# Raw Bass first version of the fused layernorm, FP8-rounded MLP gate and decayed linear attention kernel: overlaid SBUF scopes, hand-placed semaphores, runtime loops

A Trainium2 kernel in raw Bass, reviewed for correctness before it was run.

## The reference

~~~python
import numpy as np
import jax
import jax.numpy as jnp
def _softmax(x, axis=-1):
    return jax.nn.softmax(x, axis=axis)
def _gelu(x):
    return jax.nn.gelu(x, approximate=True)
def _silu(x):
    return jax.nn.silu(x)
def _sigmoid(x):
    return jax.nn.sigmoid(x)
def _layernorm(x, axis=-1, eps=1e-05):
    m = jnp.mean(x, axis=axis, keepdims=True)
    v = jnp.var(x, axis=axis, keepdims=True)
    return (x - m) / jnp.sqrt(v + eps)
def _scatter_add(tgt, idx, src, axis=0):
    return tgt.at[idx].add(src)
def _segment_sum(src, seg, n):
    return jax.ops.segment_sum(src, seg, n)
kernel_name = 'mk_recurrent_d1_jaxref_r4_699e76'
def setup_inputs(seed: int=0):
    np.random.seed(seed)
    _w = jnp.asarray
    def _L0_attn_setup():
        import jax, jax.numpy as jnp
        import numpy as np
        B, S, D = (2, 1024, 512)
        H, HKV, DH = (16, 4, 128)
        CHUNK = 64
        GROUPS = H // HKV
        def _alibi_slopes(n_heads):
            i = jnp.arange(1, n_heads + 1, dtype=jnp.float32)
            return jnp.exp2(-8.0 * i / n_heads)
        def _rope(x):
            s, d = (x.shape[2], x.shape[3])
            inv_freq = 1.0 / 10000.0 ** (jnp.arange(0, d, 2, dtype=jnp.float32) / d)
            freqs = jnp.arange(s, dtype=jnp.float32)[:, None] * inv_freq[None, :]
            cos = jnp.concatenate([jnp.cos(freqs), jnp.cos(freqs)], axis=-1)
            sin = jnp.concatenate([jnp.sin(freqs), jnp.sin(freqs)], axis=-1)
            x1, x2 = (x[..., :d // 2], x[..., d // 2:])
            rot = jnp.concatenate([-x2, x1], axis=-1)
            return x * cos[None, None] + rot * sin[None, None]
        def _lightning_attn(q, k, v):
            b, h, s, dh = q.shape
            nc = s // CHUNK
            lam = _alibi_slopes(h)
            r = jnp.arange(CHUNK, dtype=jnp.float32)
            diff = r[:, None] - r[None, :]
            diag = jnp.where(diff >= 0, jnp.exp(-lam[:, None, None] * diff), 0.0)
            q_dec = jnp.exp(-lam[:, None] * (r + 1.0))
            k_dec = jnp.exp(-lam[:, None] * (CHUNK - 1.0 - r))
            blk = jnp.exp(-lam * CHUNK)
            qc = q.reshape(b, h, nc, CHUNK, dh).transpose(2, 0, 1, 3, 4)
            kc = k.reshape(b, h, nc, CHUNK, dh).transpose(2, 0, 1, 3, 4)
            vc = v.reshape(b, h, nc, CHUNK, dh).transpose(2, 0, 1, 3, 4)
            def step(kv, inp):
                qi, ki, vi = inp
                scores = jnp.einsum('bhid,bhjd->bhij', qi, ki) * diag[None]
                o_intra = jnp.einsum('bhij,bhje->bhie', scores, vi)
                o_inter = jnp.einsum('bhid,bhde->bhie', qi * q_dec[None, :, :, None], kv)
                kv = blk[None, :, None, None] * kv + jnp.einsum('bhjd,bhje->bhde', ki * k_dec[None, :, :, None], vi)
                return (kv, o_intra + o_inter)
            kv0 = jnp.zeros((b, h, dh, dh), q.dtype)
            _, o = jax.lax.scan(step, kv0, (qc, kc, vc))
            return o.transpose(1, 2, 0, 3, 4).reshape(b, h, s, dh)
        key = jax.random.key(seed)
        ks = jax.random.split(key, 5)
        sc = 0.02
        return {'x': jax.random.normal(ks[0], (B, S, D), jnp.float32), 'wq': jax.random.normal(ks[1], (H * DH, D), jnp.float32) * sc, 'wk': jax.random.normal(ks[2], (HKV * DH, D), jnp.float32) * sc, 'wv': jax.random.normal(ks[3], (HKV * DH, D), jnp.float32) * sc, 'wo': jax.random.normal(ks[4], (D, H * DH), jnp.float32) * sc}
    _L0_attn_in = _L0_attn_setup()
    def _L0_ffn_setup():
        import jax, jax.numpy as jnp
        import numpy as np
        B, S, H, I = (1, 64, 512, 1536)
        def _quantized_matmul(x, w, scale):
            wq = w.astype(jnp.float8_e4m3fn).astype(x.dtype)
            y = jnp.einsum('bsi,io->bso', x, wq)
            return y * scale
        key = jax.random.key(seed)
        ks = jax.random.split(key, 7)
        return {'x': jax.random.normal(ks[0], (B, S, H), dtype=jnp.float32), 'gate_w': jax.random.normal(ks[1], (H, I), dtype=jnp.float32) * 0.02, 'up_w': jax.random.normal(ks[2], (H, I), dtype=jnp.float32) * 0.02, 'down_w': jax.random.normal(ks[3], (I, H), dtype=jnp.float32) * 0.02, 'gate_scale': jax.random.uniform(ks[4], (I,), dtype=jnp.float32, minval=0.5, maxval=1.5), 'up_scale': jax.random.uniform(ks[5], (I,), dtype=jnp.float32, minval=0.5, maxval=1.5), 'down_scale': jax.random.uniform(ks[6], (H,), dtype=jnp.float32, minval=0.5, maxval=1.5)}
    _L0_ffn_in = _L0_ffn_setup()
    _d = {'L0_attn_x': _L0_attn_in['x'], 'L0_attn_wq': _L0_attn_in['wq'], 'L0_attn_wk': _L0_attn_in['wk'], 'L0_attn_wv': _L0_attn_in['wv'], 'L0_attn_wo': _L0_attn_in['wo'], 'L0_ffn_gate_w': _L0_ffn_in['gate_w'], 'L0_ffn_up_w': _L0_ffn_in['up_w'], 'L0_ffn_down_w': _L0_ffn_in['down_w'], 'L0_ffn_gate_scale': _L0_ffn_in['gate_scale'], 'L0_ffn_up_scale': _L0_ffn_in['up_scale'], 'L0_ffn_down_scale': _L0_ffn_in['down_scale']}
    _x0 = _d['L0_attn_x']
    _d['L0_attn_x'] = jax.random.normal(jax.random.fold_in(jax.random.key(seed), 1), (4, 512, 512), dtype=_x0.dtype)
    del _x0
    return _d
def reference(L0_attn_x, L0_attn_wq, L0_attn_wk, L0_attn_wv, L0_attn_wo, L0_ffn_gate_w, L0_ffn_up_w, L0_ffn_down_w, L0_ffn_gate_scale, L0_ffn_up_scale, L0_ffn_down_scale):
    def _L0_attn_ref(x, wq, wk, wv, wo):
        import jax, jax.numpy as jnp
        import numpy as np
        B, S, D = (2, 1024, 512)
        H, HKV, DH = (16, 4, 128)
        CHUNK = 64
        GROUPS = H // HKV
        def _alibi_slopes(n_heads):
            i = jnp.arange(1, n_heads + 1, dtype=jnp.float32)
            return jnp.exp2(-8.0 * i / n_heads)
        def _rope(x):
            s, d = (x.shape[2], x.shape[3])
            inv_freq = 1.0 / 10000.0 ** (jnp.arange(0, d, 2, dtype=jnp.float32) / d)
            freqs = jnp.arange(s, dtype=jnp.float32)[:, None] * inv_freq[None, :]
            cos = jnp.concatenate([jnp.cos(freqs), jnp.cos(freqs)], axis=-1)
            sin = jnp.concatenate([jnp.sin(freqs), jnp.sin(freqs)], axis=-1)
            x1, x2 = (x[..., :d // 2], x[..., d // 2:])
            rot = jnp.concatenate([-x2, x1], axis=-1)
            return x * cos[None, None] + rot * sin[None, None]
        def _lightning_attn(q, k, v):
            b, h, s, dh = q.shape
            nc = s // CHUNK
            lam = _alibi_slopes(h)
            r = jnp.arange(CHUNK, dtype=jnp.float32)
            diff = r[:, None] - r[None, :]
            diag = jnp.where(diff >= 0, jnp.exp(-lam[:, None, None] * diff), 0.0)
            q_dec = jnp.exp(-lam[:, None] * (r + 1.0))
            k_dec = jnp.exp(-lam[:, None] * (CHUNK - 1.0 - r))
            blk = jnp.exp(-lam * CHUNK)
            qc = q.reshape(b, h, nc, CHUNK, dh).transpose(2, 0, 1, 3, 4)
            kc = k.reshape(b, h, nc, CHUNK, dh).transpose(2, 0, 1, 3, 4)
            vc = v.reshape(b, h, nc, CHUNK, dh).transpose(2, 0, 1, 3, 4)
            def step(kv, inp):
                qi, ki, vi = inp
                scores = jnp.einsum('bhid,bhjd->bhij', qi, ki) * diag[None]
                o_intra = jnp.einsum('bhij,bhje->bhie', scores, vi)
                o_inter = jnp.einsum('bhid,bhde->bhie', qi * q_dec[None, :, :, None], kv)
                kv = blk[None, :, None, None] * kv + jnp.einsum('bhjd,bhje->bhde', ki * k_dec[None, :, :, None], vi)
                return (kv, o_intra + o_inter)
            kv0 = jnp.zeros((b, h, dh, dh), q.dtype)
            _, o = jax.lax.scan(step, kv0, (qc, kc, vc))
            return o.transpose(1, 2, 0, 3, 4).reshape(b, h, s, dh)
        b, s, _ = x.shape
        q = jnp.einsum('bsd,ed->bse', x, wq).reshape(b, s, H, DH).transpose(0, 2, 1, 3)
        k = jnp.einsum('bsd,ed->bse', x, wk).reshape(b, s, HKV, DH).transpose(0, 2, 1, 3)
        v = jnp.einsum('bsd,ed->bse', x, wv).reshape(b, s, HKV, DH).transpose(0, 2, 1, 3)
        q = _rope(q)
        k = _rope(k)
        k = jnp.repeat(k, GROUPS, axis=1)
        v = jnp.repeat(v, GROUPS, axis=1)
        o = _lightning_attn(q, k, v)
        o = o.transpose(0, 2, 1, 3).reshape(b, s, H * DH)
        return jnp.einsum('bse,de->bsd', o, wo)
    def _L0_ffn_ref(x, gate_w, up_w, down_w, gate_scale, up_scale, down_scale):
        import jax, jax.numpy as jnp
        import numpy as np
        B, S, H, I = (1, 64, 512, 1536)
        def _quantized_matmul(x, w, scale):
            wq = w.astype(jnp.float8_e4m3fn).astype(x.dtype)
            y = jnp.einsum('bsi,io->bso', x, wq)
            return y * scale
        gate = jax.nn.silu(_quantized_matmul(x, gate_w, gate_scale))
        up = _quantized_matmul(x, up_w, up_scale)
        fuse = gate * up
        return _quantized_matmul(fuse, down_w, down_scale)
    x = L0_attn_x
    xn = _layernorm(x, axis=-1)
    s = _L0_attn_ref(xn, L0_attn_wq, L0_attn_wk, L0_attn_wv, L0_attn_wo)
    g = _silu(_L0_ffn_ref(xn, L0_ffn_gate_w, L0_ffn_up_w, L0_ffn_down_w, L0_ffn_gate_scale, L0_ffn_up_scale, L0_ffn_down_scale))
    x = x + s * g
    return x
_drawn_inputs = setup_inputs
def setup_inputs(seed=0):
    import zlib
    import numpy as np
    out = dict(_drawn_inputs(seed))
    spreads = {}
    factors = {}
    for name, (base, spread) in spreads.items():
        noise = np.random.default_rng([zlib.crc32(name.encode()), seed]).standard_normal(out[name].shape)
        drawn = base * np.exp(spread * noise) if base else spread * noise
        out[name] = jnp.asarray(drawn.astype(out[name].dtype))
    for name, factor in factors.items():
        out[name] = (out[name] * factor).astype(out[name].dtype)
    return out
~~~

## The kernel

A first version; none has passed the check yet.

The kernel computes `x + attention(ln(x)) * silu(mlp(ln(x)))` in one launch. It normalises and transposes x, rounds the MLP weights to FP8 precision with a magic-number add, and runs the gated MLP for all four batches. It then reuses the same SBUF for a per-group attention pipeline. Matmul operands are split into float32r high and low parts for accuracy. Semaphores pipeline the five engines, and the normalised activations and the gates are spilled to DRAM and reloaded.

~~~python
from contextlib import ExitStack
import concourse.bass as bass
from concourse import mybir
F32 = mybir.dt.float32
F32R = mybir.dt.float32r
I32 = mybir.dt.int32
ALU = mybir.AluOpType
ACT = mybir.ActivationFunctionType
P = 128
NB, S, D = 4, 512, 512
H, HKV, DH = 16, 4, 128
FF = 1536
EPS = 1e-5
KT = D // P
TT = S // P
MT = FF // P
NG = HKV
HG = H // HKV
PT = 2 + HG
ROT = DH // 2
BLOCKS = [(i, j) for i in range(TT) for j in range(i + 1)]
NBL = len(BLOCKS)
LAST = [max(t for t, (i, _) in enumerate(BLOCKS) if i == q) for q in range(TT)]
LAG = 3
SRING = 4
TRING = 3
QK = 1 + HG
EXP_MASK = 0x7F800000
F8_SCALE = 1.5 * 2.0**20
F8_FLOOR = 1.5 * 2.0**14
def attention_mlp_kernel(nc, x_nat, x_t, attn_w, out_w, mlp_w, scales, rope_tab, decay_tab, ident_in, out):
    ctx = ExitStack()
    with ctx:
        sem = lambda name: ctx.enter_context(nc.semaphore(name))
        def sb(name, shape, dt=F32, scope=ctx):
            return scope.enter_context(nc.sbuf_tensor(name, shape, dt))
        xn_dram = nc.dram_tensor("xn_split", (NB, P, 2, KT, S), F32, kind="Internal").ap()
        g_dram = nc.dram_tensor("mlp_gate", (KT, P, NB * S), F32, kind="Internal").ap()
        ident = sb("ident", [P, P])
        xn0 = sb("xn0", [P, 2, KT, S], F32R)
        stage = sb("stage", [P, PT * KT * P])
        base = nc.sbuf_base
        early = ExitStack()
        x_sb = sb("x_sb", [P, 2, TT, D], scope=early)
        xn_sb = sb("xn_sb", [P, 2, D], scope=early)
        magic = sb("magic", [P, 3 * KT * P], scope=early)
        nc_top_early = nc.sbuf_base
        early.close()
        aw = sb("aw", [P, 2, PT, KT, P], F32R)
        pad = nc_top_early - nc.sbuf_base
        if pad > 0:
            sb("pad", [P, pad // 4])
        mlp = ExitStack()
        xn123 = sb("xn123", [P, NB - 1, 2, KT, S], F32R, scope=mlp)
        gu_w = sb("gu_w", [P, MT, 3, KT, P], F32R, scope=mlp)
        sg = sb("sg", [P, 2, S], scope=mlp)
        fz = sb("fz", [P, 2, S], scope=mlp)
        fsplit = sb("fsplit", [P, 3, 2, S], F32R, scope=mlp)
        gout = sb("gout", [P, 2, S], scope=mlp)
        scale_sb = sb("scale_sb", [P, 2 * MT + KT], scope=mlp)
        stats = sb("stats", [P, TT, 6], scope=mlp)
        mv = sb("mv", [P, TT, 2], scope=mlp)
        rs = sb("rs", [P, 6, TT], scope=mlp)
        rstd = sb("rstd", [P, NB, TT], scope=mlp)
        nmr = sb("nmr", [P, NB, TT], scope=mlp)
        mlp.close()
        q_r = sb("q_r", [P, 2, HG, S], F32R)
        k_r = sb("k_r", [P, 2, S], F32R)
        v_r = sb("v_r", [P, 2, TT, DH], F32R)
        rot1 = sb("rot1", [P, 2, S])
        rot2 = sb("rot2", [P, 2, S])
        vt_sb = sb("vt_sb", [P, S])
        rope = sb("rope", [P, 2, S])
        ow = sb("ow", [P, 2, HG, D], F32R)
        o_r = sb("o_r", [P, 2, HG, S], F32R)
        s_sb = sb("s_sb", [P, TRING, HG, P])
        s_r = sb("s_r", [P, SRING, 2, HG, P], F32R)
        decay = sb("decay", [P, TT, HG, P])
        acc = sb("acc", [P, NB, KT, S])
        fin_in = sb("fin_in", [P, 2, 2, S])
        fin = sb("fin", [P, 2, S])
        bank = [ctx.enter_context(nc.psum_tensor(f"bank{i}", [P, 512], F32)) for i in range(8)]
        down_ps = bank[0:4]
        gu_ps = bank[4:7]
        ln_ps = bank[7]
        sc_ps = bank[0:3]
        o_ps = [bank[3], bank[6]]
        proj_ps = bank[4:6]
        vt_ps = bank[7]
        def xn_tb(tb, part, k):
            if isinstance(tb, int) and tb == 0:
                return xn0[:, part, k, :]
            return xn123[:, tb - 1, part, k, :]
        x_in = [sem("x_in0"), sem("x_in1")]; w_in = [sem("w_in0"), sem("w_in1")]; const_in = sem("const_in"); ident_sem = sem("ident_sem")
        stats_d = sem("stats_d"); var_d = sem("var_d"); pow_c = sem("pow_c"); pow_d = sem("pow_d"); newton = sem("newton")
        rstd_d = sem("rstd_d")
        normed = sem("normed"); ln_t = sem("ln_t"); ln_hi = sem("ln_hi"); ln_lo = sem("ln_lo")
        k_exp = sem("k_exp"); k_made = sem("k_made"); k_added = sem("k_added"); w_ready = sem("w_ready")
        gu_done = sem("gu_done"); silu_d = sem("silu_d"); f_d = sem("f_d"); f_hi = sem("f_hi"); f_lo = sem("f_lo")
        down_d = sem("down_d"); gate_d = sem("gate_d"); gate_out = [sem("gate_out0"), sem("gate_out1")]; xn_out = sem("xn_out")
        aw_in = sem("aw_in"); aw_hi = sem("aw_hi"); aw_lo = sem("aw_lo")
        ow_in = sem("ow_in"); ow_hi = sem("ow_hi"); ow_lo = sem("ow_lo")
        rope_in = sem("rope_in"); decay_in = sem("decay_in"); xn_in = sem("xn_in")
        zeroed = sem("zeroed")
        proj_d = sem("proj_d"); rot_d = sem("rot_d"); qk_sum = sem("qk_sum"); qk_hi = sem("qk_hi"); qk_lo = sem("qk_lo")
        vt_copied = sem("vt_copied"); vt_d = sem("vt_d"); v_hi = sem("v_hi"); v_lo = sem("v_lo")
        score_d = sem("score_d"); decayed = sem("decayed"); s_hi = sem("s_hi"); s_lo = sem("s_lo")
        pv_d = sem("pv_d"); o_hi = sem("o_hi"); o_lo = sem("o_lo")
        out_d = sem("out_d"); acc_d = sem("acc_d")
        fin_ld = [sem("fin_ld0"), sem("fin_ld1")]; fin_p = sem("fin_p"); fin_d = sem("fin_d"); stored = [sem("stored0"), sem("stored1")]
        block = ctx.enter_context(nc.Block())
        def run_steps(eng, group_start, step):
            with eng.Fori(0, NG - 1) as g:
                group_start(g)
                with eng.Fori(0, NB - 1) as b:
                    step(g * NB + b, g, b, b + 1, False, False, False)
                step(g * NB + (NB - 1), g, NB - 1, 0, True, False, False)
            g = NG - 1
            group_start(g)
            with eng.Fori(0, NB - 1) as b:
                step(b + g * NB, g, b, b + 1, False, True, False)
            step(g * NB + NB - 1, g, NB - 1, 0, False, True, True)
        @block.sync
        def _(sp):
            def load_x(tb):
                sp.dma_start(x_sb[:, tb % 2], x_nat[tb]).then_inc(x_in[tb % 2], 16)
            def load_w(m):
                if m >= 2:
                    sp.wait_ge(w_ready, m - 1)
                half = 3 * KT * P
                sp.dma_start(stage[:, (m % 2) * half:(m % 2 + 1) * half], mlp_w[m]).then_inc(w_in[m % 2], 16)
            def spill_xn(tb):
                sp.wait_ge(ln_lo, TT * (tb + 1))
                src = xn0[:] if tb == 0 else xn123[:, tb - 1]
                sp.dma_start(xn_dram[tb], src.bitcast(F32)).then_inc(xn_out, 16)
            load_x(0)
            sp.dma_start(ident[:], ident_in).then_inc(ident_sem, 16)
            load_w(0)
            load_w(1)
            load_x(1)
            sp.dma_start(scale_sb[:], scales).then_inc(const_in, 16)
            spill_xn(0)
            sp.wait_ge(normed, TT)
            load_x(2)
            for m in range(2, MT):
                load_w(m)
                if m == 6:
                    sp.wait_ge(normed, 2 * TT)
                    load_x(3)
                    spill_xn(1)
                if m == 10:
                    spill_xn(2)
            spill_xn(3)
            def load_aw(g):
                sp.dma_start(stage[:], attn_w[g]).then_inc(aw_in, 16)
            def store_gates(tb):
                for d in range(KT):
                    sp.wait_ge(gate_d, tb * KT + d + 1)
                    sp.dma_start(g_dram[d, :, bass.ts(tb, S)], gout[:, d % 2, :]).then_inc(gate_out[d % 2], 16)
            sp.wait_ge(w_ready, MT)
            load_aw(0)
            store_gates(0)
            with sp.Fori(1, NB) as tb:
                store_gates(tb)
            sp.dma_start(rope[:], rope_tab).then_inc(rope_in, 16)
            sp.dma_start(decay[:], decay_tab[0]).then_inc(decay_in, 16)
            sp.wait_ge(aw_lo, PT)
            sp.dma_start(stage[:, 0:HG * D], out_w[0]).then_inc(ow_in, 16)
            sp.wait_ge(xn_out, 16 * NB)
            for parity in range(2):
                sp.wait_ge(gate_out[parity], 8 * KT * NB)
            def group_start(g):
                if isinstance(g, int) and g == NG - 1:
                    return
                sp.wait_ge(ow_lo, g * HG + HG)
                sp.dma_start(stage[:], attn_w[g + 1]).then_inc(aw_in, 16)
            def step(n, g, b, b_next, edge, final, last):
                if not last:
                    sp.wait_ge(proj_d, n * PT + PT)
                    sp.dma_start(xn0[:].bitcast(F32), xn_dram[b_next]).then_inc(xn_in, 16)
                if edge:
                    sp.wait_ge(decayed, n * NBL + NBL)
                    sp.dma_start(decay[:], decay_tab[g + 1]).then_inc(decay_in, 16)
                    sp.wait_ge(aw_lo, g * PT + 2 * PT)
                    sp.dma_start(stage[:, 0:HG * D], out_w[g + 1]).then_inc(ow_in, 16)
                if final:
                    def load_fin(u):
                        sp.dma_start(fin_in[:, u % 2, 0, :], x_t[u, :, bass.ts(b, S)]).then_inc(fin_ld[u % 2], 16)
                        sp.dma_start(fin_in[:, u % 2, 1, :], g_dram[u, :, bass.ts(b, S)]).then_inc(fin_ld[u % 2], 16)
                    load_fin(0)
                    load_fin(1)
                    for u in range(KT):
                        sp.wait_ge(fin_d, b * KT + u + 1)
                        sp.dma_start(out[u, :, bass.ts(b, S)], fin[:, u % 2, :]).then_inc(stored[u % 2], 16)
                        if u + 2 < KT:
                            load_fin(u + 2)
            run_steps(sp, group_start, step)
            for parity in range(2):
                sp.wait_ge(stored[parity], 8 * KT * NB)
        @block.scalar
        def _(act):
            def norm(i):
                tb, j = divmod(i, TT)
                act.wait_ge(rstd_d, tb + 1)
                if i >= 2:
                    act.wait_ge(ln_t, i - 1)
                act.activation(xn_sb[:, i % 2, :], x_sb[:, tb % 2, j, :], ACT.Identity,
                               bias=nmr[:, tb, j:j + 1], scale=rstd[:, tb, j:j + 1]).then_inc(normed, 1)
            def norm_hi(i):
                tb, j = divmod(i, TT)
                act.wait_ge(ln_t, i + 1)
                dst = xn0[:, 0, :, bass.ts(j, P)] if tb == 0 else xn123[:, tb - 1, 0, :, bass.ts(j, P)]
                act.copy(dst, ln_ps[:].rearrange("p (k c) -> p k c", k=KT)).then_inc(ln_hi, 1)
            def silu_gate(tb, m):
                act.wait_ge(gu_done, tb * (2 * MT) + 2 * m + 1)
                if m >= 2 or not (isinstance(tb, int) and tb == 0):
                    act.wait_ge(f_d, tb * MT + m - 1)
                act.activation(sg[:, m % 2, :], gu_ps[(2 * m) % 3][:], ACT.Silu,
                               scale=scale_sb[:, m:m + 1]).then_inc(silu_d, 1)
            def fuse_hi(tb, m):
                act.wait_ge(f_d, tb * MT + m + 1)
                if m >= 3 or not (isinstance(tb, int) and tb == 0):
                    act.wait_ge(down_d, tb * MT + m - 2)
                act.copy(fsplit[:, m % 3, 0, :], fz[:, m % 2, :]).then_inc(f_hi, 1)
            def gates(tb):
                act.wait_ge(down_d, tb * MT + MT)
                for d in range(KT):
                    if d >= 2 or not (isinstance(tb, int) and tb == 0):
                        act.wait_ge(gate_out[d % 2], (tb * (KT // 2) + d // 2) * 16)
                    act.activation(gout[:, d % 2, :], down_ps[d][:], ACT.Silu,
                                   scale=scale_sb[:, 2 * MT + d:2 * MT + d + 1]).then_inc(gate_d, 1)
            for i in range(TT):
                norm(i)
                norm_hi(i)
            act.wait_ge(const_in, 16)
            for m in range(MT):
                norm(TT + m)
                silu_gate(0, m)
                fuse_hi(0, m)
                norm_hi(TT + m)
            gates(0)
            def aw_split_hi(g, t):
                act.wait_ge(aw_in, g * 16 + 16)
                act.copy(aw[:, 0, t, :, :], stage[:, bass.ts(t, KT * P)]).then_inc(aw_hi, 1)
            def ow_split_hi(g):
                act.wait_ge(ow_in, g * 16 + 16)
                for h in range(HG):
                    act.copy(ow[:, 0, h, :], stage[:, bass.ts(h, D)]).then_inc(ow_hi, 1)
            act.wait_ge(w_ready, MT)
            act.wait_ge(ln_t, NB * TT)
            for t in range(PT):
                aw_split_hi(0, t)
            with act.Fori(1, NB) as tb:
                for m in range(MT):
                    silu_gate(tb, m)
                    fuse_hi(tb, m)
                gates(tb)
            act.wait_ge(down_d, NB * MT)
            for parity in range(2):
                act.wait_ge(gate_out[parity], 8 * KT * NB)
            act.wait_ge(xn_out, 16 * NB)
            def qk_round(n, r):
                first = isinstance(n, int) and n == 0
                act.wait_ge(qk_sum, n * QK + r + 1)
                if not first:
                    act.wait_ge(score_d, n * NBL)
                dst = k_r[:, 0, :] if r == 0 else q_r[:, 0, r - 1, :]
                act.copy(dst, rot1[:, r % 2, :]).then_inc(qk_hi, 1)
            def copy_vt(n):
                act.wait_ge(proj_d, n * PT + 2)
                if not (isinstance(n, int) and n == 0):
                    act.wait_ge(vt_d, n)
                act.copy(vt_sb[:], proj_ps[1][:]).then_inc(vt_copied, 1)
            def v_round(n):
                act.wait_ge(vt_d, n + 1)
                if not (isinstance(n, int) and n == 0):
                    act.wait_ge(pv_d, n * NBL)
                act.copy(v_r[:, 0, :, :], vt_ps[:].rearrange("p (t e) -> p t e", t=TT)).then_inc(v_hi, 1)
            def projections(n, early=lambda: None):
                early()
                copy_vt(n)
                qk_round(n, 0)
                qk_round(n, 1)
                v_round(n)
                for r in range(2, QK):
                    qk_round(n, r)
            def o_round(n, i):
                act.wait_ge(pv_d, n * NBL + LAST[i] + 1)
                if not (isinstance(n, int) and n == 0) and i == 0:
                    act.wait_ge(out_d, n * KT)
                act.copy(o_r[:, 0, :, bass.ts(i, P)],
                         o_ps[i % 2][:].rearrange("p (h c) -> p h c", h=HG)).then_inc(o_hi, 1)
            def score_round(n, t):
                act.wait_ge(decayed, n * NBL + t + 1)
                if t >= SRING:
                    act.wait_ge(pv_d, n * NBL + t - SRING + 1)
                elif t == 0:
                    if_later(act, n, lambda: act.wait_ge(pv_d, n * NBL))
                act.copy(s_r[:, t % SRING, 0, :, :], s_sb[:, t % TRING, :, :]).then_inc(s_hi, 1)
            def step(n, g, b, b_next, edge, final, last):
                for t in range(NBL):
                    score_round(n, t)
                    if edge and 1 <= t <= PT:
                        aw_split_hi(g + 1, t - 1)
                    for i in range(TT):
                        if t == LAST[i] + LAG + 1:
                            o_round(n, i)
                for i in range(TT):
                    if LAST[i] + LAG + 1 >= NBL:
                        o_round(n, i)
                if not last:
                    projections(n + 1)
                if edge:
                    act.wait_ge(out_d, n * KT + KT)
                    ow_split_hi(g + 1)
            projections(0)
            ow_split_hi(0)
            run_steps(act, lambda g: None, step)
        @block.vector
        def _(dve):
            def mean_var(tb):
                dve.wait_ge(x_in[tb % 2], 16 * (tb // 2 + 1))
                for j in range(TT):
                    dve.bn_stats(stats[:, j, :], x_sb[:, tb % 2, j, :]).then_inc(stats_d, 1)
                dve.wait_ge(stats_d, TT * (tb + 1))
                for j in range(TT):
                    dve.bn_aggr(mv[:, j, :], stats[:, j, :]).then_inc(newton, 1)
                dve.wait_ge(newton, 9 * tb + 4)
                dve.tensor_scalar(rs[:, 0, :], mv[:, :, 1], EPS, None, ALU.add).then_inc(var_d, 1)
            def inv_std(tb):
                dve.wait_ge(pow_d, tb + 1)
                c = 9 * tb + 4
                dve.tensor_tensor(rs[:, 3, :], rs[:, 2, :], rs[:, 2, :], ALU.mult).then_inc(newton, 1)
                dve.wait_ge(newton, c + 1)
                dve.tensor_tensor(rs[:, 4, :], rs[:, 3, :], rs[:, 0, :], ALU.mult).then_inc(newton, 1)
                dve.wait_ge(newton, c + 2)
                dve.tensor_scalar(rs[:, 5, :], rs[:, 4, :], -0.5, 1.5, ALU.mult, ALU.add).then_inc(newton, 1)
                dve.wait_ge(newton, c + 3)
                dve.tensor_tensor(rstd[:, tb, :], rs[:, 5, :], rs[:, 2, :], ALU.mult).then_inc(newton, 1)
                dve.wait_ge(newton, c + 4)
                dve.tensor_tensor(rs[:, 3, :], mv[:, :, 0], rstd[:, tb, :], ALU.mult).then_inc(newton, 1)
                dve.wait_ge(newton, c + 5)
                dve.tensor_scalar(nmr[:, tb, :], rs[:, 3, :], -1.0, None, ALU.mult).then_inc(rstd_d, 1)
            def norm_lo(i):
                tb, j = divmod(i, TT)
                dve.wait_ge(ln_hi, i + 1)
                parts = xn0 if tb == 0 else xn123[:, tb - 1]
                hi = parts[:, 0, :, bass.ts(j, P)]
                lo = parts[:, 1, :, bass.ts(j, P)]
                dve.tensor_tensor(lo, ln_ps[:].rearrange("p (k c) -> p k c", k=KT), hi.bitcast(F32),
                                  ALU.subtract).then_inc(ln_lo, 1)
            half = 3 * KT * P
            def w_magic(m):
                raw = stage[:, (m % 2) * half:(m % 2 + 1) * half]
                dve.wait_ge(w_in[m % 2], 16 * (m // 2 + 1))
                if m >= 1:
                    dve.wait_ge(k_added, m)
                dve.tensor_scalar(magic[:].bitcast(I32), raw.bitcast(I32), EXP_MASK, None,
                                  ALU.bitwise_and).then_inc(k_exp, 1)
                dve.wait_ge(k_exp, m + 1)
                dve.wait_ge(w_ready, m) if m >= 1 else None
                dve.tensor_scalar(magic[:], magic[:], F8_SCALE, F8_FLOOR, ALU.mult, ALU.max).then_inc(k_made, 1)
            def w_round(m):
                raw = stage[:, (m % 2) * half:(m % 2 + 1) * half]
                dve.wait_ge(k_added, m + 1)
                dve.tensor_tensor(gu_w[:, m, :, :, :], raw.rearrange("p (a k c) -> p a k c", a=3, k=KT),
                                  magic[:].rearrange("p (a k c) -> p a k c", a=3, k=KT),
                                  ALU.subtract).then_inc(w_ready, 1)
            def fuse(tb, m):
                dve.wait_ge(gu_done, tb * (2 * MT) + 2 * m + 2)
                dve.wait_ge(silu_d, tb * MT + m + 1)
                if m >= 2 or not (isinstance(tb, int) and tb == 0):
                    dve.wait_ge(f_lo, tb * MT + m - 1)
                dve.scalar_tensor_tensor(out=fz[:, m % 2, :], in0=gu_ps[(2 * m + 1) % 3][:],
                                         scalar=scale_sb[:, MT + m:MT + m + 1], in1=sg[:, m % 2, :],
                                         op0=ALU.mult, op1=ALU.mult).then_inc(f_d, 1)
            mean_var(0)
            w_magic(0)
            inv_std(0)
            w_round(0)
            mean_var(1)
            for i in range(TT):
                norm_lo(i)
            w_magic(1)
            inv_std(1)
            w_round(1)
            dve.wait_ge(const_in, 16)
            for m in range(MT):
                if m + 2 < MT:
                    w_magic(m + 2)
                if m % TT == 1 and m // TT + 2 < NB:
                    mean_var(m // TT + 2)
                fuse(0, m)
                norm_lo(TT + m)
                if m + 2 < MT:
                    w_round(m + 2)
                if m % TT == 2 and m // TT + 2 < NB:
                    inv_std(m // TT + 2)
            def aw_split_lo(g, t):
                dve.wait_ge(aw_hi, g * PT + t + 1)
                dve.tensor_tensor(aw[:, 1, t, :, :],
                                  stage[:, bass.ts(t, KT * P)].rearrange("p (k c) -> p k c", k=KT),
                                  aw[:, 0, t, :, :].bitcast(F32), ALU.subtract).then_inc(aw_lo, 1)
            def ow_split_lo(g):
                for h in range(HG):
                    dve.wait_ge(ow_hi, g * HG + h + 1)
                    dve.tensor_tensor(ow[:, 1, h, :], stage[:, bass.ts(h, D)],
                                      ow[:, 0, h, :].bitcast(F32), ALU.subtract).then_inc(ow_lo, 1)
            for t in range(PT):
                aw_split_lo(0, t)
            with dve.Fori(1, NB) as tb:
                for m in range(MT):
                    fuse(tb, m)
            dve.wait_ge(down_d, NB * MT)
            for parity in range(2):
                dve.wait_ge(gate_out[parity], 8 * KT * NB)
            dve.wait_ge(xn_out, 16 * NB)
            dve.wait_ge(rope_in, 16)
            def rotate(n, r):
                first = isinstance(n, int) and n == 0
                tile = 0 if r == 0 else r + 1
                ps = proj_ps[tile % 2]
                dve.wait_ge(proj_d, n * PT + tile + 1)
                if r >= 2:
                    dve.wait_ge(qk_lo, n * QK + r - 1)
                elif r == 0 and not first:
                    dve.wait_ge(qk_lo, n * QK)
                dve.tensor_tensor(rot1[:, r % 2, :], ps[:], rope[:, 0, :], ALU.mult)
                dve.tensor_tensor(rot2[0:ROT, r % 2, :], ps[ROT:, :], rope[0:ROT, 1, :], ALU.mult)
                dve.tensor_tensor(rot2[ROT:, r % 2, :], ps[0:ROT, :], rope[ROT:, 1, :], ALU.mult).then_inc(rot_d, 1)
            def v_rest(n):
                dve.wait_ge(v_hi, n + 1)
                dve.tensor_tensor(v_r[:, 1, :, :], vt_ps[:].rearrange("p (t e) -> p t e", t=TT),
                                  v_r[:, 0, :, :].bitcast(F32), ALU.subtract).then_inc(v_lo, 1)
            def projections(n, skip_first=False):
                if not skip_first:
                    rotate(n, 0)
                rotate(n, 1)
                rotate(n, 2)
                v_rest(n)
                for r in range(3, QK):
                    rotate(n, r)
            def decay_block(n, t):
                i, j = BLOCKS[t]
                dve.wait_ge(score_d, n * NBL + t + 1)
                if t >= TRING:
                    dve.wait_ge(s_lo, n * NBL + t - TRING + 1)
                elif t == 0:
                    if_later(dve, n, lambda: dve.wait_ge(s_lo, n * NBL))
                dve.tensor_tensor(s_sb[:, t % TRING, :, :], sc_ps[t % TRING][:].rearrange("p (h c) -> p h c", h=HG),
                                  decay[:, i - j, :, :], ALU.mult).then_inc(decayed, 1)
            def o_rest(n, i):
                dve.wait_ge(o_hi, n * TT + i + 1)
                dve.tensor_tensor(o_r[:, 1, :, bass.ts(i, P)], o_ps[i % 2][:].rearrange("p (h c) -> p h c", h=HG),
                                  o_r[:, 0, :, bass.ts(i, P)].bitcast(F32), ALU.subtract).then_inc(o_lo, 1)
            def accumulate(n, b, u):
                dve.wait_ge(out_d, n * KT + u + 1)
                dve.tensor_tensor(acc[:, b, u, :], proj_ps[u % 2][:], acc[:, b, u, :], ALU.add).then_inc(acc_d, 1)
            def finish(n, b, u):
                accumulate(n, b, u)
                dve.wait_ge(acc_d, n * KT + KT + u + 1)
                dve.wait_ge(fin_ld[u % 2], b * 64 + (u // 2 + 1) * 32)
                dve.tensor_tensor(fin_in[:, u % 2, 1, :], acc[:, b, u, :], fin_in[:, u % 2, 1, :],
                                  ALU.mult).then_inc(fin_p, 1)
                dve.wait_ge(fin_p, b * KT + u + 1)
                if u >= 2:
                    dve.wait_ge(stored[u % 2], (b * (KT // 2) + u // 2) * 16)
                else:
                    if_later(dve, b, lambda: dve.wait_ge(stored[u % 2], b * (KT // 2) * 16))
                dve.tensor_tensor(fin[:, u % 2, :], fin_in[:, u % 2, 1, :], fin_in[:, u % 2, 0, :],
                                  ALU.add).then_inc(fin_d, 1)
            def group_start(g):
                dve.wait_ge(decay_in, g * 16 + 16)
            def step(n, g, b, b_next, edge, final, last):
                for t in range(NBL):
                    decay_block(n, t)
                    if edge and 1 <= t <= PT:
                        aw_split_lo(g + 1, t - 1)
                    for i in range(TT):
                        if t == LAST[i] + LAG + 1:
                            o_rest(n, i)
                if not last:
                    rotate(n + 1, 0)
                for i in range(TT):
                    if LAST[i] + LAG + 1 >= NBL:
                        o_rest(n, i)
                if not last:
                    projections(n + 1, skip_first=True)
                for u in range(KT):
                    if final:
                        finish(n, b, u)
                    else:
                        accumulate(n, b, u)
                if edge:
                    ow_split_lo(g + 1)
            projections(0)
            dve.wait_ge(zeroed, 1)
            dve.sem_inc(acc_d, KT)
            ow_split_lo(0)
            run_steps(dve, group_start, step)
        @block.gpsimd
        def _(pool):
            pool.memset(rs[:, 1, :], -0.5).then_inc(pow_c, 1)
            pool.wait_ge(pow_c, 1)
            def power(tb):
                pool.wait_ge(var_d, tb + 1)
                if tb >= 1:
                    pool.wait_ge(rstd_d, tb)
                pool.tensor_tensor(rs[:, 2, :], rs[:, 0, :], rs[:, 1, :], ALU.pow).then_inc(pow_d, 1)
            half = 3 * KT * P
            def w_add(m):
                raw = stage[:, (m % 2) * half:(m % 2 + 1) * half]
                pool.wait_ge(k_made, m + 1)
                pool.tensor_tensor(raw, raw, magic[:], ALU.add).then_inc(k_added, 1)
            def fuse_rest(tb, m):
                pool.wait_ge(f_hi, tb * MT + m + 1)
                pool.tensor_tensor(fsplit[:, m % 3, 1, :], fz[:, m % 2, :], fsplit[:, m % 3, 0, :].bitcast(F32),
                                   ALU.subtract).then_inc(f_lo, 1)
            power(0)
            w_add(0)
            power(1)
            w_add(1)
            for m in range(MT):
                if m + 2 < MT:
                    w_add(m + 2)
                if m % TT == 1 and m // TT + 2 < NB:
                    power(m // TT + 2)
                fuse_rest(0, m)
            with pool.Fori(1, NB) as tb:
                for m in range(MT):
                    fuse_rest(tb, m)
            pool.wait_ge(down_d, NB * MT)
            for parity in range(2):
                pool.wait_ge(gate_out[parity], 8 * KT * NB)
            pool.wait_ge(xn_out, 16 * NB)
            def qk_add(n, r):
                pool.wait_ge(rot_d, n * QK + r + 1)
                pool.tensor_tensor(rot1[:, r % 2, :], rot1[:, r % 2, :], rot2[:, r % 2, :], ALU.add).then_inc(qk_sum, 1)
            def qk_rest(n, r):
                pool.wait_ge(qk_hi, n * QK + r + 1)
                dst, hi = (k_r[:, 1, :], k_r[:, 0, :]) if r == 0 else (q_r[:, 1, r - 1, :], q_r[:, 0, r - 1, :])
                pool.tensor_tensor(dst, rot1[:, r % 2, :], hi.bitcast(F32), ALU.subtract).then_inc(qk_lo, 1)
            def projections(n):
                qk_add(n, 0)
                for r in range(1, QK):
                    qk_add(n, r)
                    qk_rest(n, r - 1)
                qk_rest(n, QK - 1)
            def score_rest(n, t):
                pool.wait_ge(s_hi, n * NBL + t + 1)
                pool.tensor_tensor(s_r[:, t % SRING, 1, :, :], s_sb[:, t % TRING, :, :],
                                   s_r[:, t % SRING, 0, :, :].bitcast(F32), ALU.subtract).then_inc(s_lo, 1)
            def step(n, g, b, b_next, edge, final, last):
                for t in range(NBL):
                    score_rest(n, t)
                if not last:
                    projections(n + 1)
            projections(0)
            pool.memset(acc[:], 0.0).then_inc(zeroed, 1)
            run_steps(pool, lambda g: None, step)
        @block.tensor
        def _(pe):
            def products(dst, pairs, start=True, stop=True):
                for x, (a, b) in enumerate(pairs):
                    last = pe.matmul(dst, a, b, start=start and x == 0, stop=stop and x == len(pairs) - 1)
                return last
            def ln_transpose(i):
                pe.wait_ge(normed, i + 1)
                if i >= 1:
                    pe.wait_ge(ln_lo, i)
                for k in range(KT):
                    last = pe.transpose(ln_ps[:, bass.ts(k, P)], xn_sb[:, i % 2, bass.ts(k, P)], ident[:])
                last.then_inc(ln_t, 1)
            def gate_up(tb, m, s):
                q = 2 * m + s
                first = isinstance(tb, int) and tb == 0
                if not first or q >= 3:
                    was = q - 3
                    pe.wait_ge(f_d if was % 2 else silu_d, tb * MT + was // 2 + 1)
                products(gu_ps[q % 3][:], [(gu_w[:, m, s, k, :], xn_tb(tb, part, k))
                                           for part in range(2) for k in range(KT)]).then_inc(gu_done, 1)
            def down(tb, m):
                pe.wait_ge(f_lo, tb * MT + m + 1)
                if m == 0 and not (isinstance(tb, int) and tb == 0):
                    pe.wait_ge(gate_d, tb * KT)
                for d in range(KT):
                    last = products(down_ps[d][:], [(gu_w[:, m, 2, d, :], fsplit[:, m % 3, part, :]) for part in range(2)],
                                    start=(m == 0), stop=(m == MT - 1))
                last.then_inc(down_d, 1)
            pe.wait_ge(ident_sem, 16)
            for i in range(TT):
                ln_transpose(i)
            pe.wait_ge(ln_lo, TT)
            for m in range(MT):
                pe.wait_ge(w_ready, m + 1)
                gate_up(0, m, 0)
                gate_up(0, m, 1)
                ln_transpose(TT + m)
                if m >= 1:
                    down(0, m - 1)
            down(0, MT - 1)
            pe.wait_ge(ln_lo, NB * TT)
            with pe.Fori(1, NB) as tb:
                for m in range(MT):
                    gate_up(tb, m, 0)
                    gate_up(tb, m, 1)
                    if m >= 1:
                        down(tb, m - 1)
                down(tb, MT - 1)
            SPLIT = [(0, 0), (0, 1), (1, 0)]
            def project(n, tile, g_edge=None):
                first = isinstance(n, int) and n == 0
                if g_edge is not None:
                    pe.wait_ge(aw_lo, g_edge * PT + tile + 1)
                if tile == 0 and not first:
                    pe.wait_ge(xn_in, n * 16)
                if tile < 2:
                    if not first:
                        pe.wait_ge(acc_d, (n - 1) * KT + 3 + tile)
                elif tile == 3:
                    pe.wait_ge(vt_copied, n + 1)
                else:
                    pe.wait_ge(rot_d, n * QK + max(tile - 2, 1))
                products(proj_ps[tile % 2][:], [(aw[:, a, tile, k, :], xn0[:, c, k, :])
                                                for a, c in SPLIT for k in range(KT)]).then_inc(proj_d, 1)
            def transpose_v(n):
                pe.wait_ge(vt_copied, n + 1)
                if not (isinstance(n, int) and n == 0):
                    pe.wait_ge(v_lo, n)
                for j in range(TT):
                    last = pe.transpose(vt_ps[:, bass.ts(j, P)], vt_sb[:, bass.ts(j, P)], ident[:])
                last.then_inc(vt_d, 1)
            def projections(n, g_edge=None, skip_first=False):
                for tile in range(skip_first, PT):
                    project(n, tile, g_edge)
                    if tile == 3:
                        transpose_v(n)
            def scores(n, t):
                i, j = BLOCKS[t]
                if t >= TRING:
                    pe.wait_ge(decayed, n * NBL + t - TRING + 1)
                elif t == 0:
                    pe.wait_ge(qk_lo, n * QK + QK)
                    if_later(pe, n, lambda: pe.wait_ge(decayed, n * NBL))
                products(sc_ps[t % TRING][:], [(k_r[:, a, bass.ts(j, P)], q_r[:, c, :, bass.ts(i, P)])
                                               for a, c in SPLIT]).then_inc(score_d, 1)
            def times_v(n, t):
                i, j = BLOCKS[t]
                if t == 0:
                    pe.wait_ge(v_lo, n + 1)
                if j == 0:
                    if i >= 2:
                        pe.wait_ge(o_lo, n * TT + i - 1)
                    elif i == 0:
                        if_later(pe, n, lambda: pe.wait_ge(o_lo, n * TT))
                pe.wait_ge(s_lo, n * NBL + t + 1)
                products(o_ps[i % 2][:], [(v_r[:, a, j, :], s_r[:, t % SRING, c, :, :]) for a, c in SPLIT],
                         start=(j == 0), stop=(j == i)).then_inc(pv_d, 1)
            def out_projection(n, g, u, last):
                if u >= 2 or last:
                    pe.wait_ge(acc_d, n * KT + KT + u - 1)
                else:
                    pe.wait_ge(rot_d, n * QK + 2 * QK + u - 1)
                products(proj_ps[u % 2][:], [(ow[:, a, h, bass.ts(u, P)], o_r[:, c, h, :])
                                             for h in range(HG) for a, c in SPLIT]).then_inc(out_d, 1)
            def step(n, g, b, b_next, edge, final, last):
                g_edge = g + 1 if edge else None
                for t in range(NBL + LAG):
                    if t < NBL:
                        scores(n, t)
                    if t == NBL and not last:
                        project(n + 1, 0, g_edge)
                    if t >= LAG:
                        times_v(n, t - LAG)
                if not last:
                    projections(n + 1, g_edge, skip_first=True)
                pe.wait_ge(o_lo, n * TT + TT)
                pe.wait_ge(ow_lo, g * HG + HG)
                for u in range(KT):
                    out_projection(n, g, u, last)
            pe.wait_ge(silu_d, NB * MT)
            pe.wait_ge(f_d, NB * MT)
            projections(0, 0)
            pe.wait_ge(gate_d, NB * KT)
            run_steps(pe, lambda g: None, step)
def if_later(eng, n, wait):
    if not isinstance(n, int) or n > 0:
        wait()
def _constants():
    import numpy as np
    f = np.float32
    inv = f(1.0) / np.power(f(10000.0), np.arange(0, DH, 2, dtype=f) / f(DH)).astype(f)
    angle = (np.arange(S, dtype=f)[:, None] * inv[None, :]).astype(f).T.astype(np.float64)
    cos, sin = np.cos(angle), np.sin(angle)
    rope = np.stack([np.concatenate([cos, cos]), np.concatenate([-sin, sin])], axis=1).astype(f)
    lam = np.exp2(-8.0 * np.arange(1, H + 1, dtype=np.float64) / H)
    j = np.arange(P)[:, None, None]
    dist = P * np.arange(TT)[None, :, None] + np.arange(P)[None, None, :] - j
    table = np.where(dist >= 0, np.exp(-lam[:, None, None, None] * np.maximum(dist, 0)), 0.0)
    decay = table.reshape(NG, HG, P, TT, P).transpose(0, 2, 3, 1, 4).astype(f)
    return rope, np.ascontiguousarray(decay), np.eye(P, dtype=f)
def kernel(L0_attn_x, L0_attn_wq, L0_attn_wk, L0_attn_wv, L0_attn_wo, L0_ffn_gate_w, L0_ffn_up_w, L0_ffn_down_w,
           L0_ffn_gate_scale, L0_ffn_up_scale, L0_ffn_down_scale):
    import numpy as np
    import concourse.bacc as bacc
    from concourse.bass_utils import run_bass_kernel_spmd
    c = np.ascontiguousarray
    x = np.asarray(L0_attn_x)
    x_nat = c(x.reshape(NB, TT, P, D).transpose(0, 2, 1, 3))
    x_t = c(x.reshape(NB * S, KT, P).transpose(1, 2, 0))
    wq = np.asarray(L0_attn_wq).reshape(NG, HG, DH, KT, P)
    wk = np.asarray(L0_attn_wk).reshape(NG, 1, DH, KT, P)
    wv = np.asarray(L0_attn_wv).reshape(NG, 1, DH, KT, P)
    attn_w = c(np.concatenate([wk, wv, wq], axis=1).transpose(0, 4, 1, 3, 2).reshape(NG, P, PT * KT * P))
    out_w = c(np.asarray(L0_attn_wo).reshape(D, NG, HG, P).transpose(1, 3, 2, 0).reshape(NG, P, HG * D))
    gu = [np.asarray(w).reshape(KT, P, MT, P).transpose(2, 1, 0, 3) for w in (L0_ffn_gate_w, L0_ffn_up_w)]
    dw = np.asarray(L0_ffn_down_w).reshape(MT, P, KT, P)
    mlp_w = c(np.stack(gu + [dw], axis=2).reshape(MT, P, 3 * KT * P))
    scales = c(np.concatenate([np.asarray(L0_ffn_gate_scale).reshape(MT, P), np.asarray(L0_ffn_up_scale).reshape(MT, P),
                               np.asarray(L0_ffn_down_scale).reshape(KT, P)]).T)
    rope, decay, ident = _constants()
    arrays = {"x_nat": x_nat, "x_t": x_t, "attn_w": attn_w, "out_w": out_w, "mlp_w": mlp_w, "scales": scales,
              "rope": rope, "decay": decay, "ident": ident}
    nc = bacc.Bacc("TRN2", target_bir_lowering=False, num_devices=1)
    args = [nc.dram_tensor(f"in_{k}", a.shape, F32, kind="ExternalInput").ap() for k, a in arrays.items()]
    out = nc.dram_tensor("out_t", (KT, P, NB * S), F32, kind="ExternalOutput").ap()
    attention_mlp_kernel(nc, *args, out)
    r = run_bass_kernel_spmd(nc, [{f"in_{k}": a for k, a in arrays.items()}], core_ids=[0])
    got = r.results[0]["out_t"]
    return got.reshape(D, NB, S).transpose(1, 2, 0)
~~~

## The check

The check is the build for the chip, then a run in the instruction-level simulator with its race detector on. The run must end, and the outputs must be finite and agree with the reference within bounds. The ways it can end:

A. it passes
B. a data race: two accesses to the same memory (SBUF, PSUM or DRAM) that nothing orders, a PSUM bank conflict among them
C. a semaphore race: a wait that different increments can meet, or an increment or clear that is not ordered with a wait and can change what the wait sees
D. deadlock or hang: instructions wait on each other for ever, whether the build finds the cycle, the simulator stops, or the run times out
E. NaN or inf turns up in an output or on the way
F. wrong values: finite, but they differ from the reference by more than the check allows
G. a read of memory that was never written or still holds another tile's data, or an access out of bounds
H. the build refuses the kernel: no space, an operand or instruction that the hardware rules do not allow, or a check of the builder such as low-precision accumulation
I. the chip stops the program with an error

## The review, before the run

**SBUF overlay (most risk).** Shared buffers, `aw` and the pad end at 55,808 bytes per partition. The `mlp` scope ends at 203,744 and the attention scope at 203,264, both under about 208 KiB.

Offsets within the overlay:
- `xn123` is 0–49152, so `xn123[:, 2]` is 32768–49152. `gu_w` is 49152–122880.
- `rope` is 34816–38912, inside `xn123[:, 2]`. `decay` is 94208–102400, inside `gu_w`.

ScalarE, VectorE and GpSimd each wait `down_d`, `gate_out` and `xn_out` before touching the overlay.

The sync engine does not. After the last `store_gates(tb)` it issues `sp.dma_start(rope[:], rope_tab)`. Its `sp.wait_ge(xn_out, 16 * NB)` comes only after the `rope`, `decay` and `out_w` loads.
- `spill_xn(3)` is a DMA that reads `xn123[:, 2]`, and `xn_out` reports its completion.
- `gate_d` proves that PE finished with `xn123`. Nothing leading to `gate_d` waits on `xn_out`.
- So the spill's read and the rope load's write share bytes, and no wait on `xn_out` orders them. The Trainium skill's DMA page gives the completion semaphore as the ordering to rely on, though it says earlier reads finish before a later descriptor completes.

This is the least trusted place. `decay` is safe, since `gu_w` has only PE readers and `gate_d` covers them.

**Same-engine order.** `w_magic(m)` overwrites `magic` in its first op, while `w_round(m-1)` on VectorE read it. `dve.wait_ge(w_ready, m)` sits after that first op. Only in-order execution protects this write-after-read, which is probably accepted. In `rotate`, only the third op increments `rot_d`; in-order completion covers the first two. The `newton` counts are 4 + 5 per batch and match `9 * tb + 4`.

**Early overlay.** `aw` covers `x_sb`, `xn_sb` and `magic`. ScalarE waits `w_ready` 12 and `ln_t` 16 first, and VectorE follows `aw_hi`. Safe.

**MLP.**
- `gu_ps` rotates over three banks and 24 % 3 = 0. Negative `was` values give `f_d >= 12tb-1`, `silu_d >= 12tb` and `f_d >= 12tb`, all correct.
- `sg`, `fz`, `fsplit` and `gout` reuse waits match distances 2, 2, 3 and 2.
- `load_w(7)` follows `spill_xn(1)`, which needs `ln_lo` 8. That is reached at m=3, before VectorE wants w7 at m=5. No cycle.

**Attention.**
- `acc_d` starts at 4 through `sem_inc`. `project(n+1, 0)` needs 4n+3 and tile 1 needs 4n+4, exactly the previous users of those banks.
- `out_projection` waits `rot_d` 5n+9 and 5n+10, then `acc_d` 4n+5 and 4n+6. Correct.
- Score ring 3, split ring 4 and the two output banks are guarded by `decayed`, `pv_d` and `o_lo`. `LAST` = [0, 2, 5, 9], and the placement has no cycle.
- `stage` alternates `attn_w` and `out_w` through `aw_lo` and `ow_lo`. `decay` reload waits `decayed`.

**PSUM.** ScalarE always reads a shared bank before VectorE, through `ln_hi`, `v_hi` or `o_hi`. PE waits for the last reader. Each group has its own bank and a start flag.

**DMA semaphores.** `x_in`, `w_in`, `gate_out`, `fin_ld` and `stored` are split by parity, and each reuse follows a full wait, except that the two loads of one `load_fin` share `fin_ld[u % 2]` and are waited only as a total of 32. The four `xn_out` spills are waited only as the total 64. Final totals of 128 match.

**Numerics and layout.** `F8_SCALE` gives step 2^(e-3) and `F8_FLOOR` gives 2^-9, as e4m3 needs. The decay table equals the chunked recurrence. RoPE signs, GQA grouping and weight transposes agree with the reference. `acc` is zeroed before use.

**Build doubts.** `act.copy(aw[:, 0, t, :, :], stage[:, bass.ts(t, KT * P)])` pairs a [128,4,128] output with a [128,512] input, unlike the neighbouring copies, which rearrange. Matmuls also write a 2-D output from a 3-D moving operand. A strict shape check would refuse these. float32r data reloaded through a bitcast DMA is a smaller doubt.

Chances: A 30, B 45, C 4, D 3, E 2, F 4, G 2, H 9, I 1.

Forecast: B

## The result

The version failed with a data race.

~~~text
RaceCondition: Single-core race (core 0)
WRITE(magic) without proper synchronization with prior op READ(magic) which is DVE instruction #40, but this WRITE is only synchronized with DVE instructions through #38.
Prior Instruction I-1110 : DVE TensorTensor wait:S[k_added]>=2 out=[dt.float32r@gu_w_set+1536:[[18432, 128], [1, 1536]]] in=[dt.float32@stage_set+1536:[[3072, 128], [1, 1536]], dt.float32@magic_set:[[1536, 128], [1, 1536]]] op=AluOpType.subtract  update:S[w_ready]++1
Current Instruction I-1114 : DVE TensorScalarPtr wait:S[k_added]>=2 out=[dt.int32@magic_set:[[1536, 128], [1, 1536]]] in=[dt.int32@stage_set:[[3072, 128], [1, 1536]], 2139095040] op0=AluOpType.bitwise_and reverse0=False op1=AluOpType.bypass reverse1=False apply_transpose=False is_tensor_scalar_addr=False is_scalar_tensor_tensor=False is_tensor_tensor_scan=False negate_second_output=False  update:S[k_exp]++1
~~~

## The repair

A later version passed the same check. Against the failing version:

~~~diff
--- before.py
+++ after.py
@@ -320,6 +320,8 @@
         def _(dve):
             def mean_var(tb):
                 dve.wait_ge(x_in[tb % 2], 16 * (tb // 2 + 1))
+                if tb >= 1:
+                    dve.wait_ge(rstd_d, tb)
                 for j in range(TT):
                     dve.bn_stats(stats[:, j, :], x_sb[:, tb % 2, j, :]).then_inc(stats_d, 1)
                 dve.wait_ge(stats_d, TT * (tb + 1))
@@ -354,11 +356,10 @@
                 raw = stage[:, (m % 2) * half:(m % 2 + 1) * half]
                 dve.wait_ge(w_in[m % 2], 16 * (m // 2 + 1))
                 if m >= 1:
-                    dve.wait_ge(k_added, m)
+                    dve.wait_ge(w_ready, m)
                 dve.tensor_scalar(magic[:].bitcast(I32), raw.bitcast(I32), EXP_MASK, None,
                                   ALU.bitwise_and).then_inc(k_exp, 1)
                 dve.wait_ge(k_exp, m + 1)
-                dve.wait_ge(w_ready, m) if m >= 1 else None
                 dve.tensor_scalar(magic[:], magic[:], F8_SCALE, F8_FLOOR, ALU.mult, ALU.max).then_inc(k_made, 1)
             def w_round(m):
                 raw = stage[:, (m % 2) * half:(m % 2 + 1) * half]
@@ -469,9 +470,8 @@
                     if_later(dve, b, lambda: dve.wait_ge(stored[u % 2], b * (KT // 2) * 16))
                 dve.tensor_tensor(fin[:, u % 2, :], fin_in[:, u % 2, 1, :], fin_in[:, u % 2, 0, :],
                                   ALU.add).then_inc(fin_d, 1)
-            def group_start(g):
+            def step(n, g, b, b_next, edge, final, last):
                 dve.wait_ge(decay_in, g * 16 + 16)
-            def step(n, g, b, b_next, edge, final, last):
                 for t in range(NBL):
                     decay_block(n, t)
                     if edge and 1 <= t <= PT:
@@ -497,7 +497,7 @@
             dve.wait_ge(zeroed, 1)
             dve.sem_inc(acc_d, KT)
             ow_split_lo(0)
-            run_steps(dve, group_start, step)
+            run_steps(dve, lambda g: None, step)
         @block.gpsimd
         def _(pool):
             pool.memset(rs[:, 1, :], -0.5).then_inc(pow_c, 1)
~~~

## Which parts matter

Each of these was run through the same check:

- only the part of the repair at lines 323 to 323 (from `for j in range(TT):`) of the failing version: failed with a data race, as before
- only the part of the repair at lines 357 to 357 (from `dve.wait_ge(k_added, m)`) of the failing version: passed the check
- only the part of the repair at lines 361 to 361 (from `dve.wait_ge(w_ready, m) if m >= 1 else None`) of the failing version: failed with a data race, as before
- only the part of the repair at lines 500 to 500 (from `run_steps(dve, group_start, step)`) of the failing version: failed with a data race, as before

## Why

**The fault.** `magic` is a single buffer that every weight tile m reuses. Its last reader in trip m-1 is `w_round(m-1)` on VectorE, which subtracts `magic[:]` and increments `w_ready`. Its next writer is the first operation of `w_magic(m)`, the `ALU.bitwise_and` into `magic[:].bitcast(I32)`.

Before that write `w_magic(m)` itself waits only for `w_in` and `dve.wait_ge(k_added, m)`. `k_added` reports GpSimd's add, which comes before `w_round(m-1)` and says nothing about its read. The wait that does report that read, `dve.wait_ge(w_ready, m) if m >= 1 else None`, stands one operation too late, after the write.

**Matching the message.** The prior instruction waits `k_added>=2`, writes `gu_w_set+1536` and updates `w_ready`, so it is `w_round(1)`. The current one has constant 2139095040, which is `EXP_MASK`, waits `k_added>=2` and updates `k_exp`, so it is the first operation of `w_magic(2)`.

Counting VectorE compute instructions from one:
- `mean_var(0)` is 1–9, `w_magic(0)` 10–11, `inv_std(0)` 12–17 and `w_round(0)` 18.
- `mean_var(1)` is 19–27, the four `norm_lo` calls 28–31 and `w_magic(1)` 32–33.
- `inv_std(1)` is 34–39 and `w_round(1)` is 40.

The VectorE wait that reaches furthest into its own work before that write is `dve.wait_ge(newton, c + 5)`, before the `nmr` operation at 39. It covers 38, the `mv` times `rstd` product. `k_added>=2` reaches back only to 33, through `k_made`. This gives the message's "READ(magic) which is DVE instruction #40" and "only synchronized with DVE instructions through #38".

Trip m=1 escapes the same report. Between `w_round(0)` at 18 and the write at 32, `mean_var(1)` waits `newton` 13, which covers instructions up to 26. That order is incidental.

**The repair.** The decisive edit replaces `dve.wait_ge(k_added, m)` with `dve.wait_ge(w_ready, m)` before the mask operation. Alone, it passed the check.

It is a real ordering. `w_ready` reaches m when `w_round(m-1)` completes, and `w_round(m-1)` itself waited for `k_added` m, so the old condition is implied. No deadlock follows, since `w_round(m-1)` always precedes `w_magic(m)` in VectorE's program.

**The rest of the repair.**
- Deleting the late `w_ready` wait failed alone. With the early wait in place, the late one is redundant.
- The `rstd_d` wait in `mean_var` failed alone. It is not needed: `mv` is already protected by the `stats_d` wait ahead of `bn_aggr`, and `stats` by the `newton` wait of the previous batch.
- Changing the `run_steps` call failed alone. Moving the `decay_in` wait into `step` was not run alone. The version that passed with only the `w_ready` edit kept the original `group_start`, so neither is needed.

**Not settled.** The parts that failed are reported only as a data race; their messages are not printed. The `rope` load over the bytes that `spill_xn(3)` reads is unchanged in the passing one-line repair. The check therefore accepts it, but no run shows by what rule.

## On a chip

Harm on a chip is not shown. The Trainium skill's VectorE page says the next operation normally starts only after the previous pipeline empties, which would let the old read finish first. It also says unheld operations can start earlier, and its stale-data measurements concern reads after writes, so a write after a read on one engine is not settled.

## The review in hindsight

The letter was right, but the race was placed elsewhere. The review called the `rope` load over `spill_xn(3)` the least trusted place, and that code is unchanged in the one-line repair that passed.

It did find the real pair: "`dve.wait_ge(w_ready, m)` sits after that first op." The next sentence went wrong in its last clause: "Only in-order execution protects this write-after-read, which is probably accepted." That acceptance was assumed without a check.

The code argued against it. The author waits on VectorE's own results throughout `inv_std` through `newton`, and on `k_exp` between the two operations of `w_magic`; those waits order reads after writes, so they hint at the rule rather than show it. A `w_ready` wait two statements below the write also suggested that this very reader needed ordering.

Counting would have shown that no wait covers the read and that program order alone is left. The last wait on VectorE's own progress covers instruction 38, `w_round(1)` is instruction 40, and before its first write `w_magic(2)` adds only the `w_in` and `k_added` waits, neither of which reaches 40.

The doubts about the shapes of `aw` copies and about matmul operands were closed by the run: the build accepted them.

## What to carry to other kernels

When one scratch buffer is reused each trip, find its last reader on each engine and check that a wait on that reader's own semaphore, or on one that implies it, stands before the first write of the next trip. A semaphore increment that comes before that read does not cover it, and neither does program order between two VectorE instructions under this race detector. Where no such wait is visible, number the engine's instructions and see how far its waits reach, through other engines too, since an early trip can be covered by unrelated waits while a later one is not.
